# Decoder trunk: placing the routing-rank product among the score-maximum products, and the tensor engine's wait for the negated maxima

A Trainium2 kernel in raw Bass, reviewed for correctness before it was run.

## The reference

~~~python
import numpy as np
import jax
import jax.numpy as jnp
def _softmax(x, axis=-1):
    return jax.nn.softmax(x, axis=axis)
def _gelu(x):
    return jax.nn.gelu(x, approximate=True)
def _silu(x):
    return jax.nn.silu(x)
def _sigmoid(x):
    return jax.nn.sigmoid(x)
def _layernorm(x, axis=-1, eps=1e-05):
    m = jnp.mean(x, axis=axis, keepdims=True)
    v = jnp.var(x, axis=axis, keepdims=True)
    return (x - m) / jnp.sqrt(v + eps)
def _scatter_add(tgt, idx, src, axis=0):
    return tgt.at[idx].add(src)
def _segment_sum(src, seg, n):
    return jax.ops.segment_sum(src, seg, n)
kernel_name = 'mk_decoder_preln_d1_seqx_r4_966d47'
def setup_inputs(seed: int=0):
    np.random.seed(seed)
    _w = jnp.asarray
    def _rec_inputs():
        import jax
        import jax.numpy as jnp
        _rk = jax.random.key(seed)
        x = -0.000125 + 0.9999 * jax.random.normal(jax.random.fold_in(_rk, 1), (16, 256, 256), jnp.float32)
        _lenS = 256 - jax.random.randint(jax.random.fold_in(_rk, 7), (16,), 0, max(1, 256 // 4) + 1, jnp.int32)
        _lenS2 = 77 - jax.random.randint(jax.random.fold_in(_rk, 8), (16,), 0, max(1, 77 // 4) + 1, jnp.int32)
        _ctx_768P = jax.random.normal(jax.random.fold_in(_rk, 11), (16, 16, 192), jnp.float32)
        _ctx_768c = jax.random.dirichlet(jax.random.fold_in(_rk, 511), 0.3 * jnp.ones((16,), jnp.float32), (16, 77))
        _ctx_768t = jnp.einsum('bsk,bkd->bsd', _ctx_768c, _ctx_768P)
        _ctx_768t = _ctx_768t * jax.lax.rsqrt(jnp.mean(jnp.square(_ctx_768t)) + 1e-12) * 0.953939
        ctx_768 = 0.00272024 + 0.999456 * (_ctx_768t + 0.3 * jax.random.normal(jax.random.fold_in(_rk, 611), (16, 77, 192), jnp.float32))
        return (x, ctx_768)
    x, ctx_768 = _rec_inputs()
    def _L0_attn_setup():
        import jax, jax.numpy as jnp
        import numpy as np
        WS = 8
        H = 16
        SHIFT = 4
        def _relative_position_index(ws):
            coords = np.stack(np.meshgrid(np.arange(ws), np.arange(ws), indexing='ij'))
            cf = coords.reshape(2, -1)
            rel = cf[:, :, None] - cf[:, None, :]
            rel = rel.transpose(1, 2, 0).astype(np.int64)
            rel[..., 0] += ws - 1
            rel[..., 1] += ws - 1
            rel[..., 0] *= 2 * ws - 1
            return rel.sum(-1)
        key = jax.random.key(seed)
        ks = jax.random.split(key, 5)
        B, N, C = (4, 2048, 256)
        x = jax.random.normal(ks[0], (B, N, C), dtype=jnp.float32)
        w_qkv = jax.random.normal(ks[1], (C, 3 * C), dtype=jnp.float32) * 0.02
        b_qkv = jnp.zeros((3 * C,), dtype=jnp.float32)
        w_proj = jax.random.normal(ks[2], (C, C), dtype=jnp.float32) * 0.02
        b_proj = jnp.zeros((C,), dtype=jnp.float32)
        bias_table = jax.random.normal(ks[3], ((2 * WS - 1) ** 2, H), dtype=jnp.float32) * 0.02
        return {'x': x, 'w_qkv': w_qkv, 'b_qkv': b_qkv, 'w_proj': w_proj, 'b_proj': b_proj, 'bias_table': bias_table}
    _L0_attn_all = _L0_attn_setup()
    _L0_attn_in = {k: v for k, v in _L0_attn_all.items() if k in ('w_qkv', 'b_qkv', 'w_proj', 'b_proj', 'bias_table')}
    del _L0_attn_all
    def _L0_xattn_setup():
        import jax, jax.numpy as jnp
        import numpy as np
        HEADS = 16
        DIM_HEAD = 64
        SCALE = DIM_HEAD ** (-0.5)
        QUERY_DIM = 256
        CONTEXT_DIM = 192
        INNER_DIM = HEADS * DIM_HEAD
        key = jax.random.key(seed)
        ks = jax.random.split(key, 7)
        B, Nq, Nk = (8, 1024, 77)
        x = jax.random.normal(ks[0], (B, Nq, QUERY_DIM), dtype=jnp.float32)
        context = jax.random.normal(ks[1], (B, Nk, CONTEXT_DIM), dtype=jnp.float32)
        Wq = jax.random.normal(ks[2], (QUERY_DIM, INNER_DIM), dtype=jnp.float32) * QUERY_DIM ** (-0.5)
        Wk = jax.random.normal(ks[3], (CONTEXT_DIM, INNER_DIM), dtype=jnp.float32) * CONTEXT_DIM ** (-0.5)
        Wv = jax.random.normal(ks[4], (CONTEXT_DIM, INNER_DIM), dtype=jnp.float32) * CONTEXT_DIM ** (-0.5)
        Wo = jax.random.normal(ks[5], (INNER_DIM, QUERY_DIM), dtype=jnp.float32) * INNER_DIM ** (-0.5)
        bo = jnp.zeros((QUERY_DIM,), dtype=jnp.float32)
        return {'x': x, 'context': context, 'Wq': Wq, 'Wk': Wk, 'Wv': Wv, 'Wo': Wo, 'bo': bo}
    _L0_xattn_all = _L0_xattn_setup()
    _L0_xattn_in = {k: v for k, v in _L0_xattn_all.items() if k in ('Wq', 'Wk', 'Wv', 'Wo', 'bo')}
    del _L0_xattn_all
    def _L0_ffn_setup():
        import jax, jax.numpy as jnp
        import numpy as np
        DIM = 256
        HIDDEN = 1024
        E = 8
        B, S = (2, 1024)
        key = jax.random.key(seed)
        ks = jax.random.split(key, 8)
        sd = 1.0 / np.sqrt(DIM)
        sh = 1.0 / np.sqrt(HIDDEN)
        return {'x': jax.random.normal(ks[0], (B, S, DIM), dtype=jnp.float32), 'router_w': jax.random.uniform(ks[1], (DIM, E), jnp.float32, -sd, sd), 'router_b': jax.random.uniform(ks[2], (E,), jnp.float32, -sd, sd), 'w1': jax.random.uniform(ks[3], (E, DIM, 2 * HIDDEN), jnp.float32, -sd, sd), 'b1': jax.random.uniform(ks[4], (E, 2 * HIDDEN), jnp.float32, -sd, sd), 'w2': jax.random.uniform(ks[5], (E, HIDDEN, DIM), jnp.float32, -sh, sh), 'b2': jax.random.uniform(ks[6], (E, DIM), jnp.float32, -sh, sh)}
    _L0_ffn_all = _L0_ffn_setup()
    _L0_ffn_in = {k: v for k, v in _L0_ffn_all.items() if k in ('router_w', 'router_b', 'w1', 'b1', 'w2', 'b2')}
    del _L0_ffn_all
    return {'x': x, 'ctx_768': ctx_768, 'L0_attn_w_qkv': _L0_attn_in['w_qkv'], 'L0_attn_b_qkv': _L0_attn_in['b_qkv'], 'L0_attn_w_proj': _L0_attn_in['w_proj'], 'L0_attn_b_proj': _L0_attn_in['b_proj'], 'L0_attn_bias_table': _L0_attn_in['bias_table'], 'L0_xattn_Wq': _L0_xattn_in['Wq'], 'L0_xattn_Wk': _L0_xattn_in['Wk'], 'L0_xattn_Wv': _L0_xattn_in['Wv'], 'L0_xattn_Wo': _L0_xattn_in['Wo'], 'L0_xattn_bo': _L0_xattn_in['bo'], 'L0_ffn_router_w': _L0_ffn_in['router_w'], 'L0_ffn_router_b': _L0_ffn_in['router_b'], 'L0_ffn_w1': _L0_ffn_in['w1'], 'L0_ffn_b1': _L0_ffn_in['b1'], 'L0_ffn_w2': _L0_ffn_in['w2'], 'L0_ffn_b2': _L0_ffn_in['b2']}
def reference(x, ctx_768, L0_attn_w_qkv, L0_attn_b_qkv, L0_attn_w_proj, L0_attn_b_proj, L0_attn_bias_table, L0_xattn_Wq, L0_xattn_Wk, L0_xattn_Wv, L0_xattn_Wo, L0_xattn_bo, L0_ffn_router_w, L0_ffn_router_b, L0_ffn_w1, L0_ffn_b1, L0_ffn_w2, L0_ffn_b2):
    import jax
    import jax.numpy as jnp
    def _L0_attn_ref(x, w_qkv, b_qkv, w_proj, b_proj, bias_table):
        import jax, jax.numpy as jnp
        import numpy as np
        WS = 8
        H = 16
        SHIFT = 4
        def _relative_position_index(ws):
            coords = np.stack(np.meshgrid(np.arange(ws), np.arange(ws), indexing='ij'))
            cf = coords.reshape(2, -1)
            rel = cf[:, :, None] - cf[:, None, :]
            rel = rel.transpose(1, 2, 0).astype(np.int64)
            rel[..., 0] += ws - 1
            rel[..., 1] += ws - 1
            rel[..., 0] *= 2 * ws - 1
            return rel.sum(-1)
        B, N, C = x.shape
        D = C // H
        pad_len = -N % WS
        if pad_len:
            x = jnp.pad(x, ((0, 0), (0, pad_len), (0, 0)))
        Np = N + pad_len
        if SHIFT > 0:
            x = jnp.roll(x, -SHIFT, axis=1)
        nw = Np // WS
        xw = x.reshape(B * nw, WS, C)
        qkv = xw @ w_qkv + b_qkv
        q, k, v = jnp.split(qkv, 3, axis=-1)
        def to_heads(t):
            return t.reshape(-1, WS, H, D).transpose(0, 2, 1, 3)
        q, k, v = (to_heads(q), to_heads(k), to_heads(v))
        attn = jnp.einsum('bhqd,bhkd->bhqk', q, k) * D ** (-0.5)
        idx = _relative_position_index(WS)[:WS, :WS]
        bias = bias_table[idx.reshape(-1)].reshape(WS, WS, H)
        bias = bias.transpose(2, 0, 1)
        attn = jax.nn.softmax(attn + bias[None], axis=-1)
        out = jnp.einsum('bhqk,bhkd->bhqd', attn, v)
        out = out.transpose(0, 2, 1, 3).reshape(-1, WS, C)
        out = out @ w_proj + b_proj
        out = out.reshape(B, Np, C)
        if SHIFT > 0:
            out = jnp.roll(out, SHIFT, axis=1)
        return out[:, :N, :]
    def _L0_xattn_ref(x, context, Wq, Wk, Wv, Wo, bo):
        import jax, jax.numpy as jnp
        import numpy as np
        HEADS = 16
        DIM_HEAD = 64
        SCALE = DIM_HEAD ** (-0.5)
        QUERY_DIM = 256
        CONTEXT_DIM = 192
        INNER_DIM = HEADS * DIM_HEAD
        B, Nq, _ = x.shape
        Nk = context.shape[1]
        q = x @ Wq
        k = context @ Wk
        v = context @ Wv
        q = q.reshape(B, Nq, HEADS, DIM_HEAD).transpose(0, 2, 1, 3)
        k = k.reshape(B, Nk, HEADS, DIM_HEAD).transpose(0, 2, 1, 3)
        v = v.reshape(B, Nk, HEADS, DIM_HEAD).transpose(0, 2, 1, 3)
        sim = jnp.einsum('bhid,bhjd->bhij', q, k) * SCALE
        attn = jax.nn.softmax(sim, axis=-1)
        out = jnp.einsum('bhij,bhjd->bhid', attn, v)
        out = out.transpose(0, 2, 1, 3).reshape(B, Nq, INNER_DIM)
        return out @ Wo + bo
    def _L0_ffn_ref(x, router_w, router_b, w1, b1, w2, b2):
        import jax, jax.numpy as jnp
        import numpy as np
        DIM = 256
        HIDDEN = 1024
        E = 8
        B, S = (2, 1024)
        logits = jnp.einsum('bsd,de->bse', x, router_w) + router_b
        probs = jax.nn.softmax(logits, axis=-1)
        top1 = jnp.argmax(probs, axis=-1)
        out = jnp.zeros_like(x)
        for i in range(E):
            h = jnp.einsum('bsd,df->bsf', x, w1[i]) + b1[i]
            a, g = jnp.split(h, 2, axis=-1)
            y = jnp.einsum('bsh,hd->bsd', a * jax.nn.sigmoid(g), w2[i]) + b2[i]
            out = out + jnp.where((top1 == i)[..., None], y, 0.0)
        return out
    x = x + _L0_attn_ref(_layernorm(x, axis=-1), L0_attn_w_qkv, L0_attn_b_qkv, L0_attn_w_proj, L0_attn_b_proj, L0_attn_bias_table)
    x = x + _L0_xattn_ref(_layernorm(x, axis=-1), ctx_768, L0_xattn_Wq, L0_xattn_Wk, L0_xattn_Wv, L0_xattn_Wo, L0_xattn_bo)
    x = x + _L0_ffn_ref(_layernorm(x, axis=-1), L0_ffn_router_w, L0_ffn_router_b, L0_ffn_w1, L0_ffn_b1, L0_ffn_w2, L0_ffn_b2)
    return x
_drawn_inputs = setup_inputs
def setup_inputs(seed=0):
    import zlib
    import numpy as np
    out = dict(_drawn_inputs(seed))
    spreads = {'L0_attn_b_qkv': (0.0, 0.1), 'L0_attn_b_proj': (0.0, 0.1), 'L0_xattn_bo': (0.0, 0.1)}
    factors = {'L0_attn_bias_table': 31.998, 'L0_ffn_b1': 5.971, 'L0_ffn_b2': 3.584}
    for name, (base, spread) in spreads.items():
        noise = np.random.default_rng([zlib.crc32(name.encode()), seed]).standard_normal(out[name].shape)
        drawn = base * np.exp(spread * noise) if base else spread * noise
        out[name] = jnp.asarray(drawn.astype(out[name].dtype))
    for name, factor in factors.items():
        out[name] = (out[name] * factor).astype(out[name].dtype)
    return out
~~~

## The kernel before

This version failed with a data race:

~~~text
RaceCondition: Single-core race (core 0)
READ(nm) without proper synchronization with prior op WRITE(nm) which is DVE instruction #85, but this READ is only synchronized with DVE instructions through #84.
Prior Instruction I-2165 : DVE TensorReduce wait:S[d_full]>=8 out=[dt.bfloat16@nm_set+12:[[32, 128], [1, 4]]] in=[dt.float32@psD_set+512:[[1024, 128], [77, 4], [1, 77]]] op=AluOpType.max axis=AxisListType.X negate=True  update:S[d_done]++1
Current Instruction I-4306 :  PE Matmult wait:S[d_done]>=R[PE_tmp_4303] out=[dt.bfloat16@psA_set+1024:[[4096, 16], [1, 128]]] in=[dt.bfloat16@identb_set:[[128, 128], [1, 128]], dt.bfloat16@nm_set:[[32, 128], [1, 16]]] start_tensor_calc=True stop_tensor_calc=True is_transpose=True tile_size=(128, 32) tile_position=(0, 0) 
~~~

Parts that the change does not touch are left out, as marked.

~~~python
from contextlib import ExitStack
import concourse.bass as bass
from concourse import mybir
F32 = mybir.dt.float32
F32R = mybir.dt.float32r
BF16 = mybir.dt.bfloat16
I32 = mybir.dt.int32
U32 = mybir.dt.uint32
ALU = mybir.AluOpType
ACT = mybir.ActivationFunctionType
X = mybir.AxisListType.X
P = 128
B, N, C = 16, 256, 256
KC = C // P
WS, SHIFT = 8, 4
H, D1 = 16, 16
D2 = 64
INNER = H * D2
CH = INNER // P
CTX, CTXD = 77, 192
GB = 4
NG = B // GB
BLK = N // WS
E, HID = 8, 1024
HC = HID // P
ET = 256
NT = B * N // ET + E - 1
TT = B * N // P
SCATTERED = 2 * 16
REGION = B * N + ET
EPS = 1e-5
A_ORDER = (["NM", "S0", "S1", "S2", "S3", "S4", "S5", "O0", "S6", "S7", "O1", "O2", "O3"]
           + ["XN2'", "Q0'", "Q1'", "XN3", "Q2'", "Q3'"])
D_ORDER = ([f"PV{v}" for v in range(8)] + ["PROJ'", "X2", "MAX0'", "MAX1'", "MAX2'", "MAX3'", "LOG"]
           + ["MAX4'", "MAX5'", "MAX6'", "MAX7'", "RANK"])
PAIRS = B // 2
A_FIRST = (["CTX.0"] + [f"{name}.{i + (name == 'CTX')}" for i in range(PAIRS)
                        for name in ("CTX", "K0", "K1", "K2", "V0", "V1", "V2", "V3") if name != "CTX" or i + 1 < PAIRS]
           + ["XN2'", "Q0'", "Q1'", "Q2'", "Q3'"])
D_FIRST = ["PROJ'"] + [f"MAX{m}'" for m in range(8)]
A_BANKS, D_BANKS = 4, 2
assert GB * len(A_ORDER) % A_BANKS == 0 and GB * len(D_ORDER) % D_BANKS == 0
WA_ITEMS, WD_ITEMS = 8, 12
TMP_ITEMS = 2 * WS
POOL_STEPS, VEC_STEPS = 9, 81
QKV_PARTS = {v: [(k // 3, k % 3) for k in ks] for v, ks in
             {2: [0], 3: [1, 2], 4: [3, 4], 5: [5, 6], 6: [7, 8], 7: [9, 10, 11]}.items()}
POOL_FIRST = (1, 3, 5, 7)
def at(order, first, banks, name, j, b, last=False):
    if isinstance(j, int) and j < 0:
        return first.index(name), first.index(name) % banks
    k = len(first) + [n for n in order if not (last and n.endswith("'"))].index(name)
    return j * len(order) + k, (b * len(order) + k) % banks
class Steps:
    def __init__(self, eng, sem):
        self.eng, self.sem, self.before, self.per_turn, self.turn, self.n = eng, sem, 0, 0, 0, 0
    def loop(self, turn, per_turn):
        self.before, self.n, self.turn, self.per_turn = self.before + self.n, 0, turn, per_turn
    def after_loop(self, turns):
        self.before, self.turn, self.per_turn = self.before + turns * self.per_turn, 0, 0
    def turned(self):
        assert self.n == self.per_turn, f"{self.sem}: {self.n} steps in a turn"
        self.n = 0
    def done(self, ins):
        ins.then_inc(self.sem, 1)
        self.n += 1
        self.eng.wait_ge(self.sem, self.turn * self.per_turn + (self.before + self.n))
def then(eng, ins, sem, value):
    ins.then_inc(sem, 1)
    eng.wait_ge(sem, value)
def decoder_layer(nc, x, ctx_768, w_qkv, b_qkv, w_proj, b_proj, bias_table, Wq, Wk, Wv, Wo, bo,
                  router_w, router_b, w1, b1, w2, b2, out):
    tokens = nc.dram_tensor("tokens", (B * N, 2 * C), F32, kind="Internal").ap()
    ids = nc.dram_tensor("ids", (E * REGION, 1), I32, kind="Internal").ap()
    k_cols = nc.dram_tensor("k_cols", (B, P, CH * CTX), F32, kind="Internal").ap()
    v_rows = nc.dram_tensor("v_rows", (B, CTX, INNER), F32, kind="Internal").ap()
    b1_cols = nc.dram_tensor("b1_cols", (E, P, 2 * HC), F32, kind="Internal").ap()
    def half_of(ap, j, half):
        rows = ap[bass.ds(j, 1)].rearrange("a (k r) c -> r (a k) c", r=WS)
        return rows[SHIFT:WS] if half == 0 else rows[0:SHIFT]
    with ExitStack() as whole:
        def keep(name, shape, dt=F32):
            return whole.enter_context(nc.sbuf_tensor(name, shape, dt))
        ident = keep("ident", [P, P])
        identb = keep("identb", [P, P], BF16)
        staged = keep("staged", [P, 3, HC * C])
        counts = keep("counts", [P, E])
        e_less_8 = keep("e_less_8", [P, E])
        b1_stored = whole.enter_context(nc.semaphore("b1_stored"))
        tokens_stored = [whole.enter_context(nc.semaphore(f"tokens_stored{i}")) for i in range(2)]
        scattered = whole.enter_context(nc.semaphore("scattered"))
        w_in = [whole.enter_context(nc.semaphore(f"w_in{i}")) for i in range(3)]
        trunk(nc, x, ctx_768, w_qkv, b_qkv, w_proj, b_proj, bias_table, Wq, Wk, Wv, Wo, bo, router_w, router_b, b1,
              w1, w2, half_of, tokens, tokens_stored, ids, scattered, ident, identb, staged, w_in, counts, e_less_8,
              b1_cols, b1_stored, k_cols, v_rows)
        experts(nc, w1, w2, b2, out, tokens, tokens_stored, ids, scattered, ident, staged, w_in, counts, e_less_8,
                b1_cols, b1_stored)
def trunk(nc, x, ctx_768, w_qkv, b_qkv, w_proj, b_proj, bias_table, Wq, Wk, Wv, Wo, bo, router_w, router_b, b1,
          w1, w2, half_of, tokens, tokens_stored, ids, scattered, ident, identb, staged, w_in, counts, e_less_8,
          b1_cols, b1_stored, k_cols, v_rows):
    x_flat = x.rearrange("b n c -> b (n c)")
    tokens_of = tokens.rearrange("(b n) c -> b n c", b=B)
    with ExitStack() as st:
        def sb(name, shape, dt=F32):
            return st.enter_context(nc.sbuf_tensor(name, shape, dt))
        def sem(name):
            return st.enter_context(nc.semaphore(name))
        psA = st.enter_context(nc.psum_tensor("psA", [P, A_BANKS, 512], F32))
        psD = st.enter_context(nc.psum_tensor("psD", [P, D_BANKS, 512], F32))
        psW = st.enter_context(nc.psum_tensor("psW", [P, 2, 512], F32))
# ... lines 111 to 189 left out
        a_full, a_done = sem("a_full"), sem("a_done")
        d_full, d_done = sem("d_full"), sem("d_done")
        wa_full, wa_done = sem("wa_full"), sem("wa_done")
        wd_full, wd_done = sem("wd_full"), sem("wd_done")
# ... lines 194 to 205 left out
        N_WEIGHTS = 7 + WS
        block = st.enter_context(nc.Block())
        def A(name, j, b, last=False):
            return at(A_ORDER, A_FIRST, A_BANKS, name, j, b, last)
        def Dd(name, j, b, last=False):
            return at(D_ORDER, D_FIRST, D_BANKS, name, j, b, last)
        def product_count(n, i):
            if isinstance(n, int) and n == 0:
# ... lines 214 to 228 left out
        def _(sp):
# ... lines 230 to 283 left out
            def turn(g, more):
# ... lines 285 to 287 left out
                for b in range(GB):
# ... lines 289 to 292 left out
                    if more or b < GB - 1:
                        sp.wait_ge(a_full, A("S7", j, b)[0] + 1)
                        load_keys(j + 1)
                        sp.wait_ge(d_full, Dd("PV7", j, b)[0] + 1)
                        load_values(j + 1)
            with sp.Fori(0, NG - 1) as g:
# ... lines 299 to 306 left out
        def _(pool):
# ... lines 308 to 376 left out
            def turn(g, more):
                n = g + 1
                for b in range(GB):
                    j = g * GB + b
                    last = not more and b == GB - 1
                    bias_x1(j, b)
                    if not last:
                        add_projection_bias(j + 1, b + 1, (g * 2 + (b + 1) // 2 + 1) * 32)
                    if more and b == 0:
# ... lines 386 to 395 left out
                    if more and b == 3:
                        for i in range(2, WS):
                            product_of(n, WS + i, i, True)
                    if not last:
                        norm2(j + 1)
                    norm3(j)
# ... lines 402 to 427 left out
        def _(act):
# ... lines 429 to 515 left out
            def turn(g, more):
                n = g + 1
                for b in range(GB):
# ... lines 519 to 521 left out
                    for u in range(CH):
# ... lines 523 to 531 left out
                        if u == 5:
                            output2_turned(0, j, b)
                    last = not more and b == GB - 1
                    for k in range(4):
                        if more and b == 3:
# ... lines 537 to 539 left out
                    output2_turned(3, j, b)
                    if not last:
                        round_keys(j + 1)
                        normed_turned("XN2'", xT, j, b)
                        queries_kept(0, j, b)
                        queries_kept(1, j, b)
                    normed_turned("XN3", xT3, j, b, last)
                    if not last:
                        queries_kept(2, j, b)
                        queries_kept(3, j, b)
# ... lines 550 to 553 left out
        def _(dve):
            s = Steps(dve, vec_step)
            nc.vector.memset(red[:, 0:1], 0.0).then_inc(d_done, D_BANKS)
            nc.vector.memset(red[:, 1:2], 0.0).then_inc(wd_done, 1)
            nc.vector.memset(red[:, 2:3], 0.0).then_inc(consumed, 2)
# ... lines 559 to 588 left out
            def sum_scores(n, i):
                item = n * TMP_ITEMS + i
                if not isinstance(n, int) or i in POOL_FIRST:
                    dve.wait_ge(product, product_count(n, i))
                then(dve, nc.vector.tensor_reduce(probs[:, :, i * H:(i + 1) * H],
# ... lines 594 to 607 left out
            def sum_values(n, i):
                item = n * TMP_ITEMS + WS + i
                t = products[i % 2]
                if not isinstance(n, int) or i in POOL_FIRST:
                    dve.wait_ge(product, product_count(n, WS + i))
                then(dve, nc.vector.tensor_reduce(qkv[:, i, 0:C], t[:].rearrange("p k c -> p c k"), axis=X, op=ALU.add),
                     consumed, item + 3)
            def full(name, j, b, last=False):
                item, bank = Dd(name, j, b, last)
                dve.wait_ge(d_full, item + 1)
                return psD[:, bank, :], item + D_BANKS + 1
            def start_sequence(j, b):
                ps, value = full("PROJ'", j, b)
                dve.wait_ge(xb_biased, j + 2)
                mine = x1[:, (b + 1) % 2]
                then(dve, nc.vector.tensor_tensor(mine.rearrange("p k c -> p (k c)"), ps,
                                                  xb[:, (b + 1) % 2].rearrange("p k c -> p (k c)"), ALU.add), d_done, value)
                for half in range(2):
                    ins = nc.vector.bn_stats(st2[:, 0, half, :], mine[:, half, :])
# ... lines 627 to 630 left out
                then(dve, ins, var2, j + 2)
            def maxima(m, j, b):
                for t in range(2):
                    ps, value = full(f"MAX{2 * m + t}'", j, b)
                    then(dve, nc.vector.tensor_reduce(
                        nm[:, t, 4 * m:4 * m + 4], ps[:, 0:4 * CTX].rearrange("p (h k) -> p h k", h=4),
                        axis=X, op=ALU.max, negate=True), d_done, value)
            def norm2(j, b):
                dve.wait_ge(rstd2, j + 1)
# ... lines 640 to 650 left out
            for i in range(WS):
                if i not in POOL_FIRST:
                    make_product(dve, nc.vector.tensor_tensor, 0, i, i, False, s.done)
                sum_scores(0, i)
            window_shift(0)
            window_divide(0)
            for i in range(WS):
                if i not in POOL_FIRST:
                    make_product(dve, nc.vector.tensor_tensor, 0, WS + i, i, True, s.done)
                sum_values(0, i)
            start_sequence(-1, -1)
            norm2(0, 0)
            for m in range(4):
                maxima(m, -1, -1)
            def turn(g, more):
                n = g + 1
                for b in range(GB):
# ... lines 668 to 682 left out
                    if more and b == 3:
                        sum_values(n, 2)
                        sum_values(n, 3)
                    for u in range(CH):
                        ps, value = full(f"PV{u}", j, b)
                        ps = ps.rearrange("p (h c) -> p h c", h=4)
                        if u >= 4 and u % 2 == 0:
                            dve.wait_ge(a_full, A(f"O{u // 2 - 2}", j, b)[0] + 1)
                        s.done(nc.vector.reciprocal(rden[:], ps[:, :, D2]))
                        then(dve, nc.vector.tensor_tensor(
                            o2[:, u // 2 % 2, u % 2, :].rearrange("p (h d) -> p h d", h=4),
                            ps[:, :, 0:D2], rden[:].unsqueeze(2).to_broadcast([P, 4, D2]), ALU.mult), d_done, value)
                        if more and b == 0 and u == 0:
                            norm1(n)
                        if more and b == 0 and u >= 2:
                            for part in QKV_PARTS[u]:
                                window_qkv(n, *part)
                        if more and b == 1 and u in (1, 3, 5):
                            sum_scores(n, 2 + u // 2)
                        if more and b == 2 and u == 2:
                            window_divide(n)
                        if more and b == 3 and u in (1, 3, 4, 6):
                            sum_values(n, {1: 4, 3: 5, 4: 6, 6: 7}[u])
                    last = not more and b == GB - 1
                    if not last:
                        start_sequence(j, b)
                        norm2(j + 1, b + 1)
                    ps, value = full("X2", j, b, last)
                    dve.wait_ge(x1_biased, j + 1)
                    dve.wait_ge(tokens_stored[b % 2], (g * 2 + b // 2) * 32 + 32)
                    mine = out_rows[:, b % 2, :, C:2 * C]
                    xn3 = out_rows[:, b % 2, :, 0:C]
                    then(dve, nc.vector.tensor_tensor(mine, ps.rearrange("p (k c) -> p k c", k=2), x1[:, b % 2], ALU.add),
                         d_done, value)
                    carry_waits()
                    for half in range(2):
                        ins = nc.vector.bn_stats(st2[:, 1, half, :], mine[:, half, :])
                    s.done(ins)
                    carry_waits()
                    for half in range(2):
                        ins = nc.vector.bn_aggr(mv2[:, 1, half, :], st2[:, 1, half, :])
                    then(dve, ins, var3, j + 1)
                    dve.wait_ge(rstd3, j + 1)
                    for half in range(2):
                        ins = nc.vector.tensor_scalar(xn3[:, half, :], mine[:, half, :], mv2[:, 1, half, 0:1],
                                                      rs2[:, 1, half:half + 1], ALU.subtract, ALU.mult)
                    then(dve, ins, normed3, j + 1)
                    if not last:
                        maxima(0, j, b)
                        maxima(1, j, b)
                    dve.wait_ge(scattered, j * SCATTERED + SCATTERED)
                    item, bank = Dd("LOG", j, b, last)
                    dve.wait_ge(d_full, item + 1)
                    tt, reduce = nc.vector.tensor_tensor, nc.vector.tensor_reduce
                    then(dve, tt(lg[:], psD[:, bank, 0:2 * E].rearrange("p (k e) -> p k e", k=2),
                                 rb_b[:].unsqueeze(1).to_broadcast([P, 2, E]), ALU.add), d_done, item + D_BANKS + 1)
                    over_experts = [P, 2, E]
                    s.done(reduce(best[:], lg[:], axis=X, op=ALU.max))
                    s.done(tt(cand[:], lg[:], best[:].unsqueeze(2).to_broadcast(over_experts), ALU.is_equal))
                    s.done(tt(cand[:], cand[:], e_less_8[:].unsqueeze(1).to_broadcast(over_experts), ALU.mult))
                    s.done(reduce(first[:], cand[:], axis=X, op=ALU.min))
                    s.done(tt(onehot[:], e_less_8[:].unsqueeze(1).to_broadcast(over_experts),
                              first[:].unsqueeze(2).to_broadcast(over_experts), ALU.is_equal))
                    then(dve, nc.vector.tensor_copy(onehotb[:], onehot[:]), onehot_ready, j + 1)
                    if not last:
                        maxima(2, j, b)
                        maxima(3, j, b)
                    item, bank = Dd("RANK", j, b, last)
                    dve.wait_ge(d_full, item + 1)
                    s.done(tt(rank[:], psD[:, bank, 0:2 * E].rearrange("p (k e) -> p k e", k=2),
                              counts[:].unsqueeze(1).to_broadcast(over_experts), ALU.add))
                    then(dve, tt(counts[:], counts[:], psD[:, bank, 2 * E:3 * E], ALU.add), d_done, item + D_BANKS + 1)
                    s.done(tt(rank[:], rank[:], region_row[:].unsqueeze(1).to_broadcast(over_experts), ALU.add))
                    s.done(tt(rank[:], rank[:], onehot[:], ALU.mult))
                    s.done(reduce(row[:], rank[:], axis=X, op=ALU.add))
                    then(dve, nc.vector.tensor_copy(rowi[:], row[:]), routed, j + 1)
            with dve.Fori(0, NG - 1) as g:
                s.loop(g, VEC_STEPS)
                turn(g, True)
                s.turned()
            s.after_loop(NG - 1)
            turn(NG - 1, False)
        @block.tensor
        def _(pe):
            mm = nc.tensor.matmul
            pe.wait_ge(constants, 2)
            def free(order, first, banks, done, ps, name, j, b, last):
                item, bank = at(order, first, banks, name, j, b, last)
                pe.wait_ge(done, item + 1)
                return ps[:, bank, :]
            def freeA(name, j, b, last=False):
                return free(A_ORDER, A_FIRST, A_BANKS, a_done, psA, name, j, b, last)
            def freeD(name, j, b, last=False):
                return free(D_ORDER, D_FIRST, D_BANKS, d_done, psD, name, j, b, last)
            def take_a(name, j, b, last=False):
                pe.wait_ge(a_done, A(name, j, b, last)[0] + A_BANKS + 1)
            def window_turn(n, k):
                pe.wait_ge(normed1, n * 4 + k + 1)
                pe.wait_ge(wa_done, n * WA_ITEMS + k + 1)
                for i in range(2):
                    for c in range(KC):
                        ins = nc.tensor.transpose(psW[:, k % 2, (i * KC + c) * P:(i * KC + c + 1) * P],
                                                  xw[:, 2 * k + i, c * P:(c + 1) * P], ident[:])
                ins.then_inc(wa_full, 1)
            def window_qkv(n, pair, part):
                k = 3 * pair + part
                if part == 0:
                    pe.wait_ge(wa_done, n * WA_ITEMS + pair + 3)
                if k < 2:
                    pe.wait_ge(wa_done, n * WA_ITEMS + k + 5)
                else:
                    pe.wait_ge(wd_done, n * WD_ITEMS + k)
                for i in ([2 * pair + part] if part < 2 else [2 * pair, 2 * pair + 1]):
                    cols = slice(0, 2 * C) if part < 2 else slice(2 * C, 3 * C)
                    dst = psW[:, k % 2, :] if part < 2 else psW[:, k % 2, (i % 2) * C:(i % 2 + 1) * C]
                    for c in range(KC):
                        ins = mm(dst, xnT[:, c, i, :], wqkv[:, c, cols], start=c == 0, stop=c == KC - 1)
                ins.then_inc(wd_full, 1)
            def output_turn(n, k):
                pe.wait_ge(consumed, 2 + n * TMP_ITEMS + WS + 2 * k + 2)
                if k < 2:
                    pe.wait_ge(wd_done, (n + 1) * WD_ITEMS + k)
                else:
                    pe.wait_ge(wa_done, n * WA_ITEMS + 4 + k + 1)
                for i in range(2):
                    for c in range(KC):
                        ins = nc.tensor.transpose(psW[:, k % 2, (i * KC + c) * P:(i * KC + c + 1) * P],
                                                  qkv[:, 2 * k + i, c * P:(c + 1) * P], ident[:])
                ins.then_inc(wa_full, 1)
            def project(j, b, group):
                q = (b + 1) % GB
                pe.wait_ge(wa_done, (group + 1) * WA_ITEMS + 2)
                ps = freeD("PROJ'", j, b)
                for half in range(2):
                    for c in range(KC):
                        ins = mm(ps[:, half * C:(half + 1) * C],
                                 oT[:, c, q, 4 * half:4 * half + 4, :].rearrange("p i w -> p (i w)"), wproj[:, c, :],
                                 start=c == 0, stop=c == KC - 1)
                ins.then_inc(d_full, 1)
# ... lines 822 to 846 left out
            def queries(q, j, b):
# ... lines 848 to 854 left out
                ins.then_inc(a_full, 1)
            def scores_for_max(m, j, b):
                if m == 0:
                    pe.wait_ge(kTb_ready, j + 2)
                take_a(f"Q{m}'", j, b)
                for t in range(2):
                    ps = freeD(f"MAX{2 * m + t}'", j, b)
                    for i in range(2):
                        u = 2 * m + i
# ... lines 864 to 879 left out
            for k in range(WD_ITEMS):
                window_qkv(0, k // 3, k % 3)
            pe.wait_ge(b1_kept, 1)
            pe.wait_ge(constants, 3)
            pe.wait_ge(ctx_in, 16 * 5)
            turn_context(0)
            for i in range(PAIRS):
                if i + 1 < PAIRS:
                    turn_context(i + 1)
                keys(i)
                context_values(i)
            pe.wait_ge(weights, 16 * N_WEIGHTS)
            for k in range(4):
                output_turn(0, k)
            project(-1, -1, 0)
            turn_normed(xn, "XN2'", -1, -1, normed2, 1)
            queries(0, -1, -1)
            for q in range(1, 4):
                queries(q, -1, -1)
                scores_for_max(q - 1, -1, -1)
            scores_for_max(3, -1, -1)
            def turn(g, more):
                n = g + 1
                for b in range(GB):
                    j = g * GB + b
                    def score_products(w, i):
                        for m in range(2):
                            ps = freeA(f"S{2 * w + m}", j, b)
                            rows = slice(m * D2, (m + 1) * D2)
                            mm(ps[0:CTX, i * N:(i + 1) * N], kT[rows, 2 * w + i, :], qT[rows, 2 * w + i, :],
                               start=True, stop=False)
                    def score_shifts(w, i):
                        for m in range(2):
                            ps = psA[:, A(f"S{2 * w + m}", j, b)[1], :]
                            ins = mm(ps[0:CTX, i * N:(i + 1) * N], head_row[:, 4 * w + 2 * i + m, :], nmT[:],
                                     start=False, stop=True)
                            if i == 1:
                                ins.then_inc(a_full, 1)
                    def scores(w):
                        for i in range(2):
                            score_products(w, i)
                            score_shifts(w, i)
                    def values(v):
                        w, t = v // 2, v % 2
                        if v == 0:
                            pe.wait_ge(v_in, (j + 1) * 16)
                        take_a(f"S{2 * w + 1}", j, b)
                        ps = freeD(f"PV{v}", j, b)
                        for m in range(4):
                            ins = mm(ps[:, m * P:(m + 1) * P],
                                     pT[:, (2 * w + m % 2) % 4, (m // 2) * N + t * P:(m // 2) * N + (t + 1) * P],
                                     vo[:, 4 * w + m, :], start=True, stop=True)
                        ins.then_inc(d_full, 1)
                    def turn_output2(m):
                        pe.wait_ge(d_done, Dd(f"PV{2 * m + 1}", j, b)[0] + D_BANKS + 1)
                        ps = freeA(f"O{m}", j, b)
                        for u in range(2):
                            for t in range(2):
                                ins = nc.tensor.transpose(ps[:, (2 * u + t) * P:(2 * u + t + 1) * P],
                                                          o2[:, m % 2, t, u * P:(u + 1) * P], ident[:])
                        ins.then_inc(a_full, 1)
                    last = not more and b == GB - 1
                    pe.wait_ge(k_in, (j + 1) * 16)
                    score_products(0, 0)
                    ps = freeA("NM", j, b)
                    for t in range(2):
                        pe.wait_ge(d_done, Dd(f"MAX{6 + t}'", j - 1, b - 1)[0] + D_BANKS + 1)
                        ins = nc.tensor.transpose(ps[0:H, t * 64:(t + 1) * 64].bitcast(BF16), nm[:, t, :], identb[:])
                    ins.then_inc(a_full, 1)
                    take_a("NM", j, b)
                    score_shifts(0, 0)
                    score_products(0, 1)
                    score_shifts(0, 1)
                    scores(1)
                    for v in range(8):
                        values(v)
                        if more and b == 0 and v > 2:
                            window_qkv(n, *QKV_PARTS[v][0])
                        if more and b == 0 and v in (1, 2):
                            window_turn(n, 2 * v - 2)
                            window_turn(n, 2 * v - 1)
                        if v in (1, 3):
                            scores(v // 2 + 2)
                        if more and b == 3 and v >= 4:
                            output_turn(n, v - 4)
                        if v in (2, 4, 6):
                            turn_output2(v // 2 - 1)
                        if more and b == 0 and v >= 2:
                            for part in QKV_PARTS[v][v > 2:]:
                                window_qkv(n, *part)
                    if not last:
                        project(j, b, g if b < GB - 1 else g + 1)
                    turn_output2(3)
                    ps = freeD("X2", j, b, last)
                    for half in range(2):
                        for u in range(CH):
                            if half == 0 and u % 2 == 0:
                                take_a(f"O{u // 2}", j, b)
                            ins = mm(ps[:, half * C:(half + 1) * C], o2T[:, u, half * P:(half + 1) * P], wo[:, u, :],
                                     start=u == 0, stop=u == CH - 1)
                    ins.then_inc(d_full, 1)
                    if not last:
                        turn_normed(xn, "XN2'", j, b, normed2, j + 2)
                        queries(0, j, b)
                        queries(1, j, b)
                        scores_for_max(0, j, b)
                    turn_normed(out_rows[:, b % 2, :, 0:C], "XN3", j, b, normed3, j + 1, last)
                    if not last:
                        queries(2, j, b)
                        scores_for_max(1, j, b)
                    take_a("XN3", j, b, last)
                    ps = freeD("LOG", j, b, last)
                    for half in range(2):
                        for c in range(KC):
                            ins = mm(ps[:, half * E:(half + 1) * E], xT3[:, c, half * P:(half + 1) * P], rw[:, c, :],
                                     start=c == 0, stop=c == KC - 1)
                    ins.then_inc(d_full, 1)
                    if not last:
                        queries(3, j, b)
                        scores_for_max(2, j, b)
                        scores_for_max(3, j, b)
                    pe.wait_ge(onehot_ready, j + 1)
                    ps = freeD("RANK", j, b, last)
                    mm(ps[:, 0:E], upper[:], onehotb[:, 0], start=True, stop=True)
                    mm(ps[:, E:2 * E], upper[:], onehotb[:, 1], start=True, stop=False)
                    mm(ps[:, E:2 * E], ones[:], onehotb[:, 0], start=False, stop=True)
                    for half in range(2):
                        ins = mm(ps[:, 2 * E:3 * E], ones[:], onehotb[:, half], start=half == 0, stop=half == 1)
                    ins.then_inc(d_full, 1)
            with pe.Fori(0, NG - 1) as g:
                turn(g, True)
            turn(NG - 1, False)
def experts(nc, w1, w2, b2, out, tokens, tokens_stored, ids, scattered, ident, staged, w_in, counts, e_less_8,
            b1_cols, b1_stored):
    DEPTH = 4
    PAIR = 2
    PAIRS_HID = HC // PAIR
    PIECES = 3
    with ExitStack() as st:
        def sb(name, shape, dt=F32):
            return st.enter_context(nc.sbuf_tensor(name, shape, dt))
        def sem(name):
            return st.enter_context(nc.semaphore(name))
        psH = st.enter_context(nc.psum_tensor("psH", [P, 2 * PAIR, 2, ET], F32))
        psY = st.enter_context(nc.psum_tensor("psY", [P, 2, 512], F32))
        psT = st.enter_context(nc.psum_tensor("psT", [P, KC, ET], F32))
        NX = NT - E
        NK = B * N // ET - 1
        k_tiles = sb("k_tiles", [P, NK])
        extra_no = sb("extra_no", [P, NX])
        region_row = sb("region_row2", [P, E])
        cmp = sb("cmp", [P, E, NK])
        ntiles = sb("ntiles", [P, E])
        ends = sb("ends", [P, 2, E])
        shift_row = sb("shift_row", [P, E])
        passed = sb("passed", [P, NX, E])
        tile_e = sb("tile_e", [P, NX])
        tile_ei = sb("tile_ei", [P, NT], I32)
        tile_row = sb("tile_row", [P, NX])
        tile_rowi = sb("tile_rowi", [P, NT], I32)
        whigh = [sb(f"whigh{i}", [P, PIECES, HC * C], F32R) for i in range(2)]
        wlow = [sb(f"wlow{i}", [P, PIECES, HC * C], F32R) for i in range(2)]
        b1s = sb("b1s", [P, 2, 2 * HC])
        b2s = sb("b2s", [P, 2, C])
        idle = sb("idle3", [P, 2])
        ids_now = sb("ids_now", [P, DEPTH, 2], I32)
        xs = sb("xs", [P, DEPTH, 2, 2 * C])
        xhigh = sb("xhigh", [P, 2, KC, ET], F32R)
        xlow = sb("xlow", [P, 2, KC, ET], F32R)
        sig = sb("sig", [P, 2, PAIR, ET])
        gated = sb("gated", [P, 2, PAIR, ET])
        ghigh = sb("ghigh", [P, PAIRS_HID, PAIR, ET], F32R)
        glow = sb("glow", [P, PAIRS_HID, PAIR, ET], F32R)
        ys = sb("ys", [P, 2, 2, C])
        pool_step, vec_step = sem("pool_step2"), sem("vec_step2")
        located, first_located = sem("located"), sem("first_located")
        w_high = [sem(f"w_high{i}") for i in range(PIECES)]
        w_split = [sem(f"w_split{i}") for i in range(PIECES)]
        bias_in = [sem("bias_in0"), sem("bias_in1")]
        ids_in = [sem(f"ids_in{i}") for i in range(DEPTH)]
        xs_in = [sem(f"xs_in{i}") for i in range(DEPTH)]
        y_stored = [sem("y_stored0"), sem("y_stored1")]
        x2_biased, xs_cleared = sem("x2_biased"), sem("xs_cleared")
        x_turned, x_high, x_split = sem("x_turned"), sem("x_high"), sem("x_split")
        h_full, sig_done, h_done, g_high, g_split = (sem(k) for k in ("h_full", "sig_done", "h_done", "g_high", "g_split"))
        y_full, y_done = sem("y_full"), sem("y_done")
        block = st.enter_context(nc.Block())
        TURNS = (NT - 5) // DEPTH
        def tiles(eng, tile):
            with eng.Fori(0, TURNS) as k:
                for i in range(DEPTH):
                    tile(k * DEPTH + i, i, k)
            for t in range(DEPTH * TURNS, NT):
                tile(t, t % DEPTH, t // DEPTH)
        def exists(t):
            return not isinstance(t, int) or t < NT
        @block.sync
        def _(sp):
# ... lines 1078 to 1322 left out
        def _(pe):
            mm = nc.tensor.matmul
            def turn_tokens(t, slot, turn):
                pe.wait_ge(xs_in[slot], turn * 32 + 32)
                if not isinstance(t, int) or t > 0:
                    pe.wait_ge(x_split, t)
                for c in range(KC):
# ... lines 1330 to 1380 left out
_NAMES = ["x", "ctx_768", "L0_attn_w_qkv", "L0_attn_b_qkv", "L0_attn_w_proj", "L0_attn_b_proj", "L0_attn_bias_table",
          "L0_xattn_Wq", "L0_xattn_Wk", "L0_xattn_Wv", "L0_xattn_Wo", "L0_xattn_bo", "L0_ffn_router_w",
          "L0_ffn_router_b", "L0_ffn_w1", "L0_ffn_b1", "L0_ffn_w2", "L0_ffn_b2"]
def kernel(**inputs):
# ... lines 1385 to 1389 left out
    args = [nc.dram_tensor(k, a.shape, mybir.dt.from_np(a.dtype), kind="ExternalInput").ap() for k, a in arrays.items()]
    out = nc.dram_tensor("out", (B, N, C), F32, kind="ExternalOutput").ap()
# ... lines 1392 to 1394 left out
~~~

## The change

The tensor engine transposes the negated score maxima `nm` at the head of each batch turn, so it must wait until the vector engine has written the last two groups, `MAX6'` and `MAX7'`. The change moves `RANK` ahead of those two in `D_ORDER`, and in the code of both engines. The two maxima are then the last two items before `PV0`, both in the prelude order `D_FIRST` and in every turn. The wait can therefore be written as an offset back from `PV0` of the current turn, with one formula for the first turn and all later ones.

~~~diff
--- before.py
+++ after.py
@@ -31,9 +31,9 @@
 EPS = 1e-5
 A_ORDER = (["NM", "S0", "S1", "S2", "S3", "S4", "S5", "O0", "S6", "S7", "O1", "O2", "O3"]
            + ["XN2'", "Q0'", "Q1'", "XN3", "Q2'", "Q3'"])
 D_ORDER = ([f"PV{v}" for v in range(8)] + ["PROJ'", "X2", "MAX0'", "MAX1'", "MAX2'", "MAX3'", "LOG"]
-           + ["MAX4'", "MAX5'", "MAX6'", "MAX7'", "RANK"])
+           + ["MAX4'", "MAX5'", "RANK", "MAX6'", "MAX7'"])
 PAIRS = B // 2
 A_FIRST = (["CTX.0"] + [f"{name}.{i + (name == 'CTX')}" for i in range(PAIRS)
                         for name in ("CTX", "K0", "K1", "K2", "V0", "V1", "V2", "V3") if name != "CTX" or i + 1 < PAIRS]
            + ["XN2'", "Q0'", "Q1'", "Q2'", "Q3'"])
@@ -745,14 +745,15 @@
                               first[:].unsqueeze(2).to_broadcast(over_experts), ALU.is_equal))
                     then(dve, nc.vector.tensor_copy(onehotb[:], onehot[:]), onehot_ready, j + 1)
                     if not last:
                         maxima(2, j, b)
-                        maxima(3, j, b)
                     item, bank = Dd("RANK", j, b, last)
                     dve.wait_ge(d_full, item + 1)
                     s.done(tt(rank[:], psD[:, bank, 0:2 * E].rearrange("p (k e) -> p k e", k=2),
                               counts[:].unsqueeze(1).to_broadcast(over_experts), ALU.add))
                     then(dve, tt(counts[:], counts[:], psD[:, bank, 2 * E:3 * E], ALU.add), d_done, item + D_BANKS + 1)
+                    if not last:
+                        maxima(3, j, b)
                     s.done(tt(rank[:], rank[:], region_row[:].unsqueeze(1).to_broadcast(over_experts), ALU.add))
                     s.done(tt(rank[:], rank[:], onehot[:], ALU.mult))
                     s.done(reduce(row[:], rank[:], axis=X, op=ALU.add))
                     then(dve, nc.vector.tensor_copy(rowi[:], row[:]), routed, j + 1)
@@ -942,9 +943,9 @@
                     pe.wait_ge(k_in, (j + 1) * 16)
                     score_products(0, 0)
                     ps = freeA("NM", j, b)
                     for t in range(2):
-                        pe.wait_ge(d_done, Dd(f"MAX{6 + t}'", j - 1, b - 1)[0] + D_BANKS + 1)
+                        pe.wait_ge(d_done, Dd(f"PV0", j, b)[0] + t - 2 + D_BANKS + 1)
                         ins = nc.tensor.transpose(ps[0:H, t * 64:(t + 1) * 64].bitcast(BF16), nm[:, t, :], identb[:])
                     ins.then_inc(a_full, 1)
                     take_a("NM", j, b)
                     score_shifts(0, 0)
@@ -996,17 +997,18 @@
                     ins.then_inc(d_full, 1)
                     if not last:
                         queries(3, j, b)
                         scores_for_max(2, j, b)
-                        scores_for_max(3, j, b)
                     pe.wait_ge(onehot_ready, j + 1)
                     ps = freeD("RANK", j, b, last)
                     mm(ps[:, 0:E], upper[:], onehotb[:, 0], start=True, stop=True)
                     mm(ps[:, E:2 * E], upper[:], onehotb[:, 1], start=True, stop=False)
                     mm(ps[:, E:2 * E], ones[:], onehotb[:, 0], start=False, stop=True)
                     for half in range(2):
                         ins = mm(ps[:, 2 * E:3 * E], ones[:], onehotb[:, half], start=half == 0, stop=half == 1)
                     ins.then_inc(d_full, 1)
+                    if not last:
+                        scores_for_max(3, j, b)
             with pe.Fori(0, NG - 1) as g:
                 turn(g, True)
             turn(NG - 1, False)
 def experts(nc, w1, w2, b2, out, tokens, tokens_stored, ids, scattered, ident, staged, w_in, counts, e_less_8,
~~~

## The check

The check is the build for the chip, then a run in the instruction-level simulator with its race detector on. The run must end, and the outputs must be finite and agree with the reference within bounds. The ways it can end:

A. it passes
B. a data race: two accesses to the same memory (SBUF, PSUM or DRAM) that nothing orders, a PSUM bank conflict among them
C. a semaphore race: a wait that different increments can meet, or an increment or clear that is not ordered with a wait and can change what the wait sees
D. deadlock or hang: instructions wait on each other for ever, whether the build finds the cycle, the simulator stops, or the run times out
E. NaN or inf turns up in an output or on the way
F. wrong values: finite, but they differ from the reference by more than the check allows
G. a read of memory that was never written or still holds another tile's data, or an access out of bounds
H. the build refuses the kernel: no space, an operand or instruction that the hardware rules do not allow, or a check of the builder such as low-precision accumulation
I. the chip stops the program with an error

## The review, before the run

**The reported race.** Inside `Fori` the index `j` is symbolic, so `at` cannot take its `j < 0` branch.
- The old wait evaluated `MAX6'` of turn j-1 as (j-1)*20 + 9 + 17, which is item 6 at j = 0.
- In `D_FIRST` (9 items: `PROJ'`, then `MAX0'` to `MAX7'`) the true item is 7. The wait was for 9 where 10 was needed, as the message says.

**New wait.** `Dd(f"PV0", j, b)[0] + t - 2 + D_BANKS + 1` with `PV0` = 20j + 9 gives 20j + 10 for t = 0 and 20j + 11 for t = 1.
- At j = 0 the items are 7 and 8, whose `d_done` values (item + 3) are 10 and 11.
- For j ≥ 1, `MAX6'` of turn j-1 is 20(j-1) + 9 + 18 = 20j + 7 and `MAX7'` is 20j + 8. The values match.
- Turn 15 still follows a full turn 14, so the formula holds there.
- `maxima(m)` writes `nm[:, t, 4m:4m+4]` from `MAX{2m+t}'`. The last writer for t = 0 is `MAX6'` and for t = 1 `MAX7'`, and the vector engine waits on `d_done` after each.

**Order of the D items on both engines.**
- `D_ORDER` is now `PV0`-`PV7`, `PROJ'`, `X2`, `MAX0'`-`MAX3'`, `LOG`, `MAX4'`, `MAX5'`, `RANK`, `MAX6'`, `MAX7'`.
- The tensor engine issues `scores_for_max(2)`, `RANK`, `scores_for_max(3)`.
- The vector engine consumes `maxima(2)`, `RANK`, `maxima(3)`. All three agree.
- In the last turn the primed names drop out, leaving `X2` 8, `LOG` 9, `RANK` 10. Both engines pass `last`.

**Banks.** The length stays 20, so parity is stable over turns.
- `RANK` has k = 26 (bank 0), `MAX6'` 27 (bank 1), `MAX7'` 28 (bank 0), next `PV0` bank 1.
- `freeD` for `MAX7'` waits until `RANK` is consumed. That increment sits on the `counts` add, the second reader, and the first reader is already waited for by `s.done`.
- No bank is rewritten under a reader.

**Deadlock.**
- `RANK` needs `onehot_ready`, which follows `LOG` and precedes `maxima(2)`.
- `maxima(2)` needs only `scores_for_max(2)`, issued earlier on the tensor engine.
- `MAX6'` needs `MAX5'` consumed, and `MAX7'` needs `RANK` consumed.
- `scores_for_max(3)` needs `Q3'` from the scalar engine, whose visible order does not depend on routing.
- The next turn's `score_products(0, 0)` takes S1's bank, freed by `Q2'`. No cycle appears.

**Reuse of buffers.**
- `nm` is rewritten only after `d_full` of a MAX product that follows the NM transposes on the tensor engine. The Trainium skill's TensorE page says matmuls finish in program order.
- `onehotb` is rewritten only after `RANK` of the turn before was waited for.
- `rank` crosses `maxima(3)` untouched, and its write was already waited on.
- `pT`, `o2` and `qT` keep their ordering through `a_full` and `d_full`.

**Counts.** `maxima` uses `d_done` and not the step semaphore, so `VEC_STEPS` stays 81. Only the vector engine increments `d_done`.

**PSUM groups.** Each half of an S bank finishes its product and shift before the next `start=True` clears that bank's bits. This follows the zero-region rule on the Trainium skill's PSUM page. The two NM transposes only overwrite.

**Numerics.** No arithmetic changes. The bf16 shift is common to all keys of a query and head, so softmax cancels it.

**Least trust.** The earlier run stopped at the first NM transpose, so the steady turns behind it were not exercised by that run. The left-out scalar, Pool and sync code could hold another ordering fault. The visible waits for `O0` to `O3`, `window_qkv`, `project` and `X2` worked out by count.

Chances: A 0.78, B 0.08, C 0.02, D 0.03, E 0.01, F 0.05, G 0.01, H 0.01, I 0.01.
Forecast: A

## The result

The version passed the check. It also gave the right result on a Trainium2 chip.

## Why

**What the earlier failure settles.** The race message names a write to `nm_set+12` by a DVE TensorReduce and a PE transpose that reads `nm_set` from offset 0. Those are columns 12 to 15 of `nm[:, 0, :]`, which `maxima(3, ...)` writes from `MAX6'`. The reduce reads `psD_set+512`, which is bank 1. `MAX6'` is item 7 in `D_FIRST`, and 7 % 2 is 1. In the loop the old order puts it at 20j + 26, which is bank 0, so this is the prelude's product.

The old wait was `Dd(f"MAX{6 + t}'", j - 1, b - 1)[0] + D_BANKS + 1`. Inside `Fori`, `j` is not an int, so `at` skips its `j < 0` branch. With the old order the item is 20(j-1) + 9 + 17 = 20j + 6. At j = 0 that names `MAX5'`, and the wait is for 9 where `MAX6'` gives 10. This is the one-instruction gap in the message, #84 against #85.

**Why the new count holds.** `PV0` is item 20j + 9, so the new wait is for 20j + 10 at t = 0 and 20j + 11 at t = 1. At j = 0 the writers are items 7 and 8, which give 10 and 11. For j ≥ 1 the new `D_ORDER` puts them at 20(j-1) + 9 + 18 and 20(j-1) + 9 + 19, which give the same values. In `maxima` the vector engine waits on `d_done` after each reduce, so earlier columns are covered too.

**Which half of the change does it.** With the new order the old expression also yields 20j + 7 and 20j + 8, the same numbers at every trip. With the old order the new wait would be exact at j = 0, and for j ≥ 1 it would ask for `MAX7'` and `RANK` of the turn before, which is later than needed but safe by count. So either half alone closes this race on paper. Neither half alone was run.

**Order on both engines.** Each D item is identified only by its position in the count, so `D_ORDER`, the tensor code and the vector code must agree. All three now read `MAX5'`, `RANK`, `MAX6'`, `MAX7'`.

Suppose the tensor code had kept `scores_for_max(3, j, b)` before `RANK`. `MAX6'` would then raise `d_full` to the value the vector engine awaits for `RANK`. The vector engine would read bank 0, where `MAX4'` still lies, as ranks. Not run.

**Bank reuse.** In turn 0 `RANK` is item 26, `MAX6'` 27 and `MAX7'` 28. `freeD` for `MAX7'` waits for 29, which is `RANK`'s increment. That increment sits on `tt(counts[:], counts[:], psD[:, bank, 2 * E:3 * E], ALU.add)`, the second reader of the bank, and the first reader is closed by `s.done`. Had the increment been on the first reader, `MAX7'` could have overwritten the counts. Not run.

**No cycle.** In the tensor code `scores_for_max(2, j, b)` stands before the wait on `onehot_ready`. In the vector code the `onehot_ready` increment stands before `maxima(2, j, b)`, and `RANK` is consumed before `maxima(3, j, b)`. Each of these waits points at work that comes earlier in that shared order.

**Last turn.** Primed names drop out, so `X2`, `LOG` and `RANK` are positions 8, 9 and 10 before and after the change.

**Not settled.** The pass covers the left-out scalar, Pool and sync code only as a whole. No run shows whether the reorder costs or saves time.

## On a chip

A simulator pass does not show what state the PSUM written-bits are in when a kernel starts on a chip; the Trainium skill's PSUM page says they are all set for the first kernel of a fresh runtime process, and that within a process they stay as the kernel before on that core left them. In the printed trunk code each ordinary accumulation group opens with `start=True`, so it does not lean on that state, and the chip run did give the right result. That one run samples only one set of timings; for other timings the support is the semaphore counts in the code.

## The review in hindsight

The forecast was right. The deciding step was evaluating the wait with real numbers in two regimes: "At j = 0 the items are 7 and 8, whose `d_done` values (item + 3) are 10 and 11", then 20j + 7 and 20j + 8 for later turns. That closed the reported race for the prelude and the steady turns together. Comparing the D order in three places (`D_ORDER`, tensor code, vector code) and checking the last turn separately closed the counting risk that the reorder brought in.

One thing was left unsaid. The review treats the reorder and the new wait as one repair. By its own arithmetic, the old expression gives the same values once the order is changed, so the rewritten wait adds no ordering. This does not affect the forecast.

## What to carry to other kernels

When a wait inside a runtime loop names an item of the previous trip, evaluate it at the first trip, where that item came from a prelude with its own order. A branch on a Python int, such as `isinstance(j, int) and j < 0`, is not taken for a loop register. If the prelude and the loop body end in the same items in the same order, and the count runs on from one to the other without a gap, one offset back from the next trip's first item names the same item after both; evaluate it in each case all the same. When a position in a counted sequence moves, check the order table, the producer's code and the consumer's code against each other, and the short last trip too.
